# A change to a kernel

A Trainium2 kernel in raw Bass. Each change is traced through the code before it is run; then its result is given, and at the end why.

## The inputs

The reference program's inputs, by name, type and shape:

~~~text
x: float32 [4, 512, 128]
ctx_1024: float32 [4, 77, 128]
mask_BxS2_if1: int32 [4, 77]
mask_BxSxS2_ik1: int32 [4, 512, 77]
mask_Bx1xSxS2_ik1: int32 [4, 1, 512, 77]
L0_xattn_W: float32 [128, 128]
L0_xattn_diagonal: float32 [128]
L0_ffn_w_gate: float32 [128, 8]
L0_ffn_b_gate: float32 [8]
L0_ffn_W1: float32 [8, 128, 512]
L0_ffn_b1: float32 [8, 512]
L0_ffn_W2: float32 [8, 512, 128]
L0_ffn_b2: float32 [8, 128]
L1_xattn_wq: float32 [128, 128]
L1_xattn_bq: float32 [128]
L1_xattn_wk: float32 [128, 128]
L1_xattn_bk: float32 [128]
L1_xattn_wv: float32 [128, 128]
L1_xattn_bv: float32 [128]
L1_xattn_wo: float32 [128, 128]
L1_xattn_bo: float32 [128]
L1_ffn_w_gate: float32 [384, 128]
L1_ffn_w_up: float32 [384, 128]
L1_ffn_w_down: float32 [128, 384]
L2_xattn_w_q: float32 [128, 1024]
L2_xattn_w_k: float32 [128, 1024]
L2_xattn_w_v: float32 [128, 1024]
L2_xattn_w_0: float32 [1024, 128]
L2_xattn_gamma: float32 [128]
L2_xattn_beta: float32 [128]
L2_ffn_router_w: float32 [8, 128]
L2_ffn_w1: float32 [8, 128, 512]
L2_ffn_w2: float32 [8, 512, 128]
L3_xattn_W_out: float32 [128, 128]
L3_xattn_b_out: float32 [128]
L3_ffn_gate_w: float32 [8, 128]
L3_ffn_w1: float32 [8, 512, 128]
L3_ffn_w2: float32 [8, 128, 512]
L3_ffn_w3: float32 [8, 512, 128]
~~~

## The kernel

This version passes the check below. Parts that the changes do not touch are left out, as marked.

~~~python
from contextlib import ExitStack
import numpy as np
import concourse.bass as bass
from concourse import mybir
F32 = mybir.dt.float32
BF16 = mybir.dt.bfloat16
I32 = mybir.dt.int32
U32 = mybir.dt.uint32
ALU = mybir.AluOpType
ACT = mybir.ActivationFunctionType
AX = mybir.AxisListType
RED = bass.bass_isa.ReduceOp
P = 128
D = 128
B, S, J = 4, 512, 77
N = B * S
NT = N // P
TB = NT // B
BANK = 512
H = 16
HD = D // H
HJ = H * J
QH = H // 4
QJ = QH * J
E = 8
F = 512
FC = F // P
# ... lines 28 to 41 stand in the diff
    pass
def ge(eng, sem, value):
    if not (isinstance(value, int) and value <= 0):
        eng.wait_ge(sem, value)
class Chain:
    def __init__(self, sem):
        self.sem, self.n = sem, 0
    def __call__(self, ins):
        ins.then_inc(self.sem, 1)
        self.n = self.n + 1
        return self.n
    def wait(self, eng):
        ge(eng, self.sem, self.n)
class Fetch:
    def __init__(self, sem):
        self.sem, self.n = sem, 0
    def __call__(self, ins):
        ins.then_inc(self.sem, 16)
# ... lines 60 to 71 stand in the diff
                m.dve(dve.bn_stats(m.stats[:, i, :], m.x[:, i, :]))
            m.dve.wait(dve)
            for i in range(NT):
                m.dve(dve.bn_aggr(m.mv[:, i, :], m.stats[:, i, :]))
            m.dve.wait(dve)
# ... lines 77 to 79 left out
            m.dve.wait(dve)
            m.dve(dve.scalar_tensor_tensor(m.nmr[:, :], m.mv[:, :, 0], -1.0, m.rstd[:, :], ALU.mult, ALU.mult))
            m.dve.wait(dve)
# ... lines 83 to 85 left out
            for q in (1, 3):
                dve.wait_ge(m.ln_turned, 4 * k + q + 1)
                dve.tensor_copy(m.xnT[:, q * BANK:(q + 1) * BANK], m.ps[q][:, :]).then_inc(m.ln_copied, 1)
        @block.scalar
# ... lines 90 to 100 stand in the diff
                if i % 4 == 3:
                    ins.then_inc(m.ln_turned, 1)
def load(nc, m, a):
    with nc.Block() as block:
        @block.sync
        def _(sp):
            sp.dma_start(m.x[:, :, :], a["x"].rearrange("b (i p) d -> p (b i) d", p=P)).then_inc(m.loaded, 16)
            sp.dma_start(m.ident[:, :], a["ident"]).then_inc(m.loaded, 16)
            sp.dma_start(m.ctxT[:, :, :], a["ctxT"]).then_inc(m.loaded, 16)
            for r in range(3):
                sp.dma_start(m.ctxT3[:, :, r * J:(r + 1) * J], a["ctxT"]).then_inc(m.loaded, 16)
            for name, tile in m.given.items():
                sp.dma_start(tile[:, :], a[name]).then_inc(m.loaded, 16)
            sp.wait_ge(m.loaded, 16 * (6 + len(m.given)))
        @block.vector
        def _(dve):
            m.dve(dve.memset(m.ones1[:, :], 1.0))
            dve.wait_ge(m.loaded, 16 * (6 + len(m.given)))
            for name in m.narrow:
# ... lines 120 to 126 stand in the diff
    maski = sb("a0_maski", [1, B * J], I32)
    qT = sb("a0_qT", [P, N])
    pr = sb("a0_pr", [P, B, TB, J])
    prT = sb("a0_prT", [J, N])
    mx = sb("a0_mx", [P, B, TB])
    rden = sb("a0_rden", [P, NT])
    ctx_loaded, k_ready, k_done, bias_done, q_ready, q_done, s_ready, sub_done, exp_done, t_ready, t_done, o_ready, x_done = (
        sem("a0_" + n) for n in ("ctx_loaded", "k_ready", "k_done", "bias_done", "q_ready", "q_done", "s_ready", "sub_done",
                                 "exp_done", "t_ready", "t_done", "o_ready", "x_done"))
    with nc.Block() as block:
        @block.sync
        def _(sp):
            sp.dma_start(ctxv[:, :, 0:D], a["ctx"].rearrange("b j d -> j b d")).then_inc(ctx_loaded, 16)
            sp.dma_start(maski[:, :], a["mask0"].rearrange("b j -> (b j)").unsqueeze(0)).then_inc(ctx_loaded, 16)
        @block.tensor
        def _(pe):
            pe.matmul(m.ps[7][:, 0:B * J], m.w0T[:, :], m.ctxT[:, :, :], start=True, stop=True).then_inc(k_ready, 1)
            for s in range(B + 3):
                if s < B:
                    ge(pe, q_done, s - 1)
                    pe.matmul(m.ps[s % 2][:, :], m.w0T[:, :], m.xnT[:, s * S:(s + 1) * S],
                              start=True, stop=True).then_inc(q_ready, 1)
                if 1 <= s <= B:
                    b = s - 1
                    pe.wait_ge(q_done, b + 1)
                    if b == 0:
                        pe.wait_ge(k_done, 1)
# ... lines 154 to 159 left out
                    ins.then_inc(s_ready, 1)
                if 2 <= s <= B + 1:
                    b = s - 2
                    pe.wait_ge(exp_done, b + 1)
# ... lines 164 to 166 left out
                    ins.then_inc(t_ready, 1)
                if 3 <= s:
                    b = s - 3
                    pe.wait_ge(t_done, b + 1)
# ... lines 171 to 179 left out
        def _(dve):
# ... lines 181 to 187 left out
            for s in range(B + 3):
# ... lines 189 to 199 left out
                if 3 <= s:
# ... lines 201 to 205 left out
                    m.dve.wait(dve)
# ... lines 207 to 211 left out
                    m.dve.wait(dve)
                    dve.sem_inc(x_done, 1)
        @block.scalar
        def _(act):
            for s in range(1, B + 2):
                if s <= B:
                    b = s - 1
                    act.wait_ge(sub_done, b + 1)
                    act.activation(pr[:, b, :, :], pr[:, b, :, :], ACT.Exp).then_inc(exp_done, 1)
                if s >= 2:
                    b = s - 2
                    act.wait_ge(t_ready, b + 1)
                    act.copy(prT[:, b * S:(b + 1) * S], m.ps[(4, 7)[b % 2]][0:J, :]).then_inc(t_done, 1)
def moe(nc, m, a, sem, sb, name, blocks, topk, cap, biased, gated, act_fn, x_stage):
# ... lines 226 to 235 left out
    def loads(sp):
        for n, t in weights:
# ... lines 238 to 244 stand in the diff
        sem(f"{name}_{n}") for n in (
        "logits_ready", "shifted", "exped", "sel_ready", "rank_ready", "slots_known", "index_ready", "index_done",
        "table_ready", "xn_out", "xT_ready", "xT_done", "h_ready", "h_act", "h_done", "hT_ready", "hT_done",
        "y_ready", "y_done", "gnow_done", "snow_done", "pool_pass"))
    x_in, scattered = ([sem(f"{name}_{n}{sl}") for sl in range(U)] for n in ("x_in", "scattered"))
    back_in = [sem(f"{name}_back_in{q}") for q in range(B)]
    bt = lambda ap: ap.unsqueeze(1).broadcast_to([P, NT, E])
    be = lambda ap: ap.unsqueeze(2).broadcast_to([P, NT, E])
    wt = [sb(f"{name}_wt{i}", [P, NT]) for i in range(k)]
    btabi = sb(name + "_btabi", [1, G], I32)
    gidx = sb(name + "_gidx", [P, G], U32)
    sidx = sb(name + "_sidx", [P, G], U32)
    pairs_in, pairs_out = a["pairs_in"][0:Q * P, :], a[f"{name}_pairs_out"]
    with ExitStack() as inner:
        tp = lambda n, shape, dt=F32: inner.enter_context(nc.sbuf_tensor(f"{name}_{n}", shape, dt))
        lg, l2 = tp("lg", [P, NT, E]), tp("l2", [P, NT, E])
# ... lines 261 to 277 left out
        with nc.Block() as block:
            @block.sync
            def _(sp):
                for j in range(k):
                    sp.dma_start(pairs_in[j * N:(j + 1) * N, :].rearrange("(i p) d -> p i d", p=P), m.xn[:, :, :]).then_inc(xn_out, 16)
                sp.wait_ge(xn_out, 16 * k)
            @block.tensor
            def _(pe):
                for i in range(NT):
                    ins = pe.matmul(m.ps[0][:, i * E:(i + 1) * E], m.xnT[:, i * P:(i + 1) * P], m.small[name + "_router"][:, :],
                                    start=True, stop=True)
                ins.then_inc(logits_ready, 1)
                pe.wait_ge(sel_ready, 1)
                pe.matmul(m.ps[1][:, 0:P], m.tri[:, :], sel[:, :, :], start=True, stop=True)
                pe.matmul(m.ps[2][:, 0:P], m.onesb[:, :], sel[:, :, :], start=True, stop=True).then_inc(rank_ready, 1)
                for q in range(Q):
                    pe.wait_ge(slots_known, q // NT + 1)
                    ins = pe.matmul(m.ps[3][:, 0:2 * G], rowhot[:, q, :], code[:, q, :, :], start=(q == 0), stop=(q == Q - 1))
                ins.then_inc(index_ready, 1)
            @block.scalar
            def _(act):
                act.wait_ge(shifted, 1)
                sl = tuple([slice(None)] * len(dif.shape))
                act.activation(ex[sl], dif[sl], ACT.Exp).then_inc(exped, 1)
            @block.vector
            def _(dve):
# ... lines 304 to 365 left out
                for j in range(k):
                    own = slice(j * NT, (j + 1) * NT)
                    each = lambda t, n: t.unsqueeze(2).broadcast_to([P, NT, n])
                    row = lambda t, n: t.unsqueeze(1).broadcast_to([P, NT, n])
# ... lines 370 to 408 left out
    with nc.Block() as block:
# ... lines 410 to 503 left out
        def _(dve):
            def body(n, sl):
# ... lines 506 to 530 left out
                if (at := back(n, sl, 3)):
# ... lines 532 to 535 left out
                    dve.wait_ge(y_ready, g + 1)
                    ge(dve, scattered[ss], 16 * nn)
                    if biased:
                        dve.tensor_tensor(yb[:, ss, :], m.ps[7][:, 0:D],
                                          b2[:, bass.ds(e, 1), :].rearrange("p e d -> p (e d)"), ALU.add).then_inc(y_done, 1)
# ... lines 541 to 544 left out
    with nc.Block() as block:
        @block.sync
        def _(sp):
            for q in scattered:
                sp.wait_ge(q, 16 * IT)
            rows = pairs_out.rearrange("(q p) d -> p q d", p=P)
            for b in range(B):
                for j in range(k):
                    tiles = slice(j * NT + b * TB, j * NT + (b + 1) * TB)
                    sp.dma_start(got[:, tiles, :], rows[:, tiles, :]).then_inc(back_in[b], 16)
        @block.vector
        def _(dve):
            if x_stage:
                m.dve(dve.tensor_tensor(m.x[:, :, :], m.x[:, :, :], m.xn[:, :, :], ALU.add))
                m.dve.wait(dve)
            for b in range(B):
                dve.wait_ge(back_in[b], 16 * k)
                for j in range(k):
                    for i in range(b * TB, (b + 1) * TB):
# ... lines 564 to 614 stand in the diff
    with eng.Fori(1, B) as b:
# ... lines 616 to 619 left out
def due(b, t, by):
    while t < by:
        b, t = b - 1, t + TB
    if isinstance(b, int) and not 0 <= b < B:
# ... lines 624 to 641 stand in the diff
    prT = sb(name + "_prT", [P, 2, NC * P])
    mx = sb(name + "_mx", [P, 2, H])
    rden = sb(name + "_rden", [P, 2, H])
    o = sb(name + "_o", [P, 2, D])
    oT = sb(name + "_oT", [P, 2, P])
    if masked:
        maski = sb(name + "_maski", [P, NT, J], I32)
# ... lines 649 to 682 stand in the diff
                    ge(pe, sub_done, i)
                    for r in range(4):
                        ins = pe.matmul(scores[r], qT[:, t * P:(t + 1) * P],
                                        kb[:, bass.ds(at[0], 1), r * QH:(r + 1) * QH, :].rearrange("p b h j -> p (b h j)"),
                                        start=True, stop=not masked)
                    if masked:
                        for r in range(4):
# ... lines 690 to 695 stand in the diff
                    ge(pe, x_done, i)
                    pe.transpose(OB[:, 0:P], o[:, at[1] % 2, :], m.ident[:, :]).then_inc(oT_ready, 1)
                if (at := due(b, t, 2)):
                    i = at[0] * TB + at[1]
# ... lines 700 to 753 stand in the diff
                    dve.wait_ge(pv_ready, i + 1)
                    dve.reciprocal(rden[:, at[1] % 2, :], pv[:, :, HD]).then_inc(rden_done, 1)
                    dve.wait_ge(rden_done, i + 1)
                    dve.tensor_tensor(o[:, at[1] % 2, :].rearrange("p (h e) -> p h e", e=HD), pv[:, :, 0:HD],
                                      rden[:, at[1] % 2, :].unsqueeze(2).broadcast_to([P, H, HD]), ALU.mult).then_inc(o_done, 1)
                if (at := due(b, t, 3)):
                    i = at[0] * TB + at[1]
                    dve.wait_ge(y_ready, i + 1)
                    xi = m.x[:, bass.ds(i, 1), :].rearrange("p i d -> p (i d)")
                    dve.tensor_tensor(xi, xi, OB[:, P:P + D], ALU.add).then_inc(x_done, 1)
            rotate(dve, body, 3)
# ... lines 765 to 796 stand in the diff
    G = sb("a2_G", [P, B, H, J])
    vwf = sb("a2_vwf", [P, B, NC, D])
    y = sb("a2_y", [P, NT, D])
    (w_in, mask_in, k_ready, k_done, g_ready, g_done, mm_ready, mm_done, vw_ready, vw_done, vw_back, q_done,
     s_ready, mask_applied, max_done, sub_done, exp_done, sum_done, rden_done, norm_done, t_ready, t_done,
     pv_ready, y_done, pool_pass, var_done, std_done) = (
        sem("a2_" + n) for n in (
        "w_in", "mask_in", "k_ready", "k_done", "g_ready", "g_done", "mm_ready", "mm_done", "vw_ready", "vw_done",
        "vw_back", "q_done", "s_ready", "mask_applied", "max_done", "sub_done", "exp_done", "sum_done",
        "rden_done", "norm_done", "t_ready", "t_done", "pv_ready", "y_done", "pool_pass", "var_done",
        "std_done"))
    vw_out = [sem(f"a2_vw_out{n}") for n in range(4)]
    m01 = sb("a2_m01", [P, NT, J])
    with ExitStack() as inner:
        tmp = lambda n, shape: inner.enter_context(nc.sbuf_tensor("a2_" + n, shape, F32))
        k2T, M, vw = tmp("k2T", [P, PAIRS, B * J]), tmp("M", [P, H * D]), tmp("vw", [J, B, H * D // 2])
        VH = H * D // 2 // BANK
        with nc.Block() as block:
            @block.sync
            def _(sp):
                for t, src in ((wk, a["a2_wk"]), (wqT, a["a2_wqT"]), (wvT, a["a2_wvT"]), (w0, a["a2_w0"])):
# ... lines 818 to 820 left out
                sp.dma_start(maski[:, :, :], a["mask2"].rearrange("b (i p) j -> p (b i) j", p=P)).then_inc(mask_in, 16)
# ... lines 822 to 828 left out
                rows = a["vw"].rearrange("b h j d -> b (h j) d")
                for b in range(B):
                    full = HJ // P
                    sp.dma_start(vwf[:, b, 0:full, :], rows[b, 0:full * P, :].rearrange("(c p) d -> p c d", p=P)).then_inc(vw_back, 16)
                    sp.dma_start(vwf[0:HJ - full * P, b, full, :], rows[b, full * P:, :]).then_inc(vw_back, 16)
                sp.wait_ge(vw_back, 16 * 2 * B)
            def g_pair(pe, c):
                pe.wait_ge(k_done, c + 1)
                ge(pe, g_done, 2 * c)
                for r in range(2):
                    rows = slice(KH * r, KH * r + KH)
                    pe.matmul(m.ps[2 + r][:, 0:B * J], wqT[rows, c, :], k2T[rows, c, :], start=True, stop=True).then_inc(g_ready, 1)
            @block.tensor
            def _(pe):
                pe.wait_ge(w_in, 96)
                for c in range(PAIRS):
                    ge(pe, k_done, c - 1)
                    pe.matmul(m.ps[c % 2][:, 0:B * J], wk[:, c, :], m.ctxT[:, :, :], start=True, stop=True).then_inc(k_ready, 1)
# ... lines 847 to 849 left out
                for c in range(PAIRS):
                    ge(pe, mm_done, 2 * (c - 1))
                    for r in range(2):
                        rows = slice(KH * r, KH * r + KH)
# ... lines 854 to 876 left out
            def _(act):
                for h in range(H):
                    act.wait_ge(g_ready, h + 1)
                    act.copy(G[:, :, h, :], m.ps[2 + h % 2][:, 0:B * J].rearrange("p (b j) -> p b j", b=B)).then_inc(g_done, 1)
                for n in range(B * 2 * VH):
                    half, q = n // VH, n % VH
                    act.wait_ge(vw_ready, n + 1)
                    if q == 0:
                        ge(act, vw_out[half % 4], 16 * (half // 4))
                    act.copy(vw[:, half % 4, q * BANK:(q + 1) * BANK], m.ps[n % 2][0:J, :]).then_inc(vw_done, 1)
    qT = sb("a2_qT", [P, S])
    SLOTS = 4
    pr = sb("a2_pr", [P, SLOTS, HJ])
    prT = sb("a2_prT", [P, 2, NC * P])
    mx, sm, rden = (sb("a2_" + n, [P, SLOTS, H]) for n in ("mx", "sm", "rden"))
    scores = [m.ps[i][:, 0:QJ] for i in range(4)]
    PV = m.ps[6]
    hj = lambda ap: ap.rearrange("p (h j) -> p h j", h=H)
    wide = lambda ap: ap.unsqueeze(2).broadcast_to([P, H, J])
    with nc.Block() as block:
        @block.gpsimd
        def _(pool):
            def body(b, t):
                if t == 0 and not (isinstance(b, int) and b == B):
                    ge(pool, s_ready, TB * b)
                    pool.sem_inc(pool_pass, 1)
                    pool.tensor_copy(qT[:, :], m.xnT[:, bass.ds(b * S, S)]).then_inc(q_done, 1)
                if (at := due(b, t, 1)):
                    i = at[0] * TB + at[1]
                    pool.wait_ge(rden_done, i + 1)
                    p = hj(pr[:, at[1], :])
                    pool.tensor_tensor(p, p, wide(rden[:, at[1], :]), ALU.mult).then_inc(norm_done, 1)
            rotate(pool, body, 1)
# ... lines 910 to 971 left out
        def _(act):
            def body(b, t):
# ... lines 974 to 977 left out
                if (at := due(b, t, 2)):
                    i = at[0] * TB + at[1]
                    for g, group in enumerate(GROUPS):
# ... lines 981 to 983 left out
                        bank = m.ps[4 + (NG * at[1] + g) % 2]
                        at0 = P * group[0]
                        if len(group) * P + at0 > HJ:
                            c = CHUNKS[group[-1]]
                            full = len(group) - 1
# ... lines 989 to 991 left out
                        else:
                            act.copy(prT[:, at[1] % 2, at0:at0 + len(group) * P], bank[:, 0:len(group) * P]).then_inc(t_done, 1)
            rotate(act, body, 2)
    with nc.Block() as block:
        @block.vector
        def _(dve):
            for i in range(NT):
                m.dve(dve.bn_stats(m.stats[:, i, :], y[:, i, :]))
            m.dve.wait(dve)
            for i in range(NT):
                m.dve(dve.bn_aggr(m.mv[:, i, :], m.stats[:, i, :]))
            m.dve.wait(dve)
# ... lines 1004 to 1006 left out
            m.dve.wait(dve)
            m.dve(dve.reciprocal(m.rstd[:, :], m.std[:, :]))
            m.dve.wait(dve)
            m.dve(dve.scalar_tensor_tensor(m.nmr[:, :], m.mv[:, :, 0], -1.0, m.rstd[:, :], ALU.mult, ALU.mult))
            m.dve.wait(dve)
            for i in range(NT):
                m.dve(dve.tensor_scalar(y[:, i, :], y[:, i, :], m.rstd[:, i:i + 1], m.nmr[:, i:i + 1], ALU.mult, ALU.add))
            m.dve.wait(dve)
            rows = lambda v: v[:, :].unsqueeze(1).broadcast_to([P, NT, D])
            m.dve(dve.tensor_tensor(y[:, :, :], y[:, :, :], rows(gamma), ALU.mult))
            m.dve(dve.tensor_tensor(m.x[:, :, :], m.x[:, :, :], rows(beta), ALU.add))
            m.dve.wait(dve)
            m.dve(dve.tensor_tensor(m.x[:, :, :], m.x[:, :, :], y[:, :, :], ALU.add))
            m.dve.wait(dve)
        @block.scalar
        def _(act):
            act.wait_ge(var_done, 1)
            act.activation(m.std[:, :], m.var[:, :], ACT.Sqrt).then_inc(std_done, 1)
HID = 384
HC = HID // P
# ... lines 1027 to 1033 stand in the diff
    ws, winv = sb("f1_ws", [P, NBLK]), sb("f1_winv", [P, NBLK])
    up, gate, sig = (sb("f1_" + n, [P, HC, N]) for n in ("up", "gate", "sig"))
    (w_in, w_done, wT_ready, wT_done, most_ready, most_done, xq_done, mm_ready, mm_done, up_scaled, gate_done,
     sig_done, up_done, o_done, down_ready, x_done, scale_ready) = (
        sem("f1_" + n) for n in (
        "w_in", "w_done", "wT_ready", "wT_done", "most_ready", "most_done", "xq_done", "mm_ready", "mm_done",
        "up_scaled", "gate_done", "sig_done", "up_done", "o_done", "down_ready", "x_done", "scale_ready"))
    XQ, UP, GATE, G2, OUT = range(5)
    part = sb("f1_part", [P, 5, 12])
    most, over, sc, inv = (sb("f1_" + n, [P, 5]) for n in ("most", "over", "sc", "inv"))
    scug = sb("f1_scug", [P, 1])
    col = lambda t, q: t[:, q:q + 1]
    with nc.Block() as block:
        @block.sync
        def _(sp):
            sp.dma_start(w[:, 0:HC, :], a["f1_up"]).then_inc(w_in, 16)
            sp.dma_start(w[:, HC:2 * HC, :], a["f1_gate"]).then_inc(w_in, 16)
            sp.dma_start(w[:, 2 * HC:3 * HC, :], a["f1_down"]).then_inc(w_in, 16)
        @block.gpsimd
        def _(pool):
            for n, (q, count) in enumerate(((XQ, 1), (UP, 2), (G2, 1), (OUT, 1))):
                pool.wait_ge(most_ready, n + 1)
                pool.partition_all_reduce(over[:, q:q + count], most[:, q:q + count], P, RED.max).then_inc(most_done, 1)
                if n == 1:
                    pool.wait_ge(up_scaled, 1)
                    for c in range(HC):
                        pool.tensor_scalar(up[:, c, :], up[:, c, :], col(inv, UP), MAGIC, ALU.mult, ALU.add).then_inc(up_done, 1)
        @block.tensor
        def _(pe):
# ... lines 1063 to 1068 left out
            for n in range(8 * HC):
                q, mat = n // (2 * HC), n % (2 * HC)
                ge(pe, mm_done, n - 7)
                pe.matmul(m.ps[n % 8][:, :], wT[:, mat, :], m.xnT[:, q * BANK:(q + 1) * BANK], start=True, stop=True).then_inc(mm_ready, 1)
            pe.wait_ge(mm_done, 8 * HC)
            for i in range(NT):
                if i % 4 == 0:
                    pe.wait_ge(o_done, i // 4 + 1)
# ... lines 1077 to 1082 left out
        def _(act):
            for n in range(8 * HC):
                q, mat = n // (2 * HC), n % (2 * HC)
                act.wait_ge(mm_ready, n + 1)
                act.copy((up, gate)[mat // HC][:, mat % HC, q * BANK:(q + 1) * BANK], m.ps[n % 8][:, :]).then_inc(mm_done, 1)
            for c in range(HC):
                act.wait_ge(gate_done, c + 1)
                act.activation(sig[:, c, :], gate[:, c, :], ACT.Sigmoid).then_inc(sig_done, 1)
# ... lines 1091 to 1156 left out
def build(nc, a, upto=8):
    with ExitStack() as ctx:
        def sem(name):
            return ctx.enter_context(nc.semaphore(name))
        def sb(name, shape, dt=F32):
            return ctx.enter_context(nc.sbuf_tensor(name, shape, dt))
        m = Machine()
        m.all_banks = ctx.enter_context(nc.psum_tensor("banks", [P, 8, BANK], F32))
        m.ps = [m.all_banks[:, i, :] for i in range(8)]
        m.x, m.xn = sb("x", [P, NT, D]), sb("xn", [P, NT, D])
        m.xnT = sb("xnT", [P, N])
        m.ident = sb("ident", [P, P])
        m.ctxT = sb("ctxT", [P, B, J])
        m.ctxT3 = sb("ctxT3", [P, B, 3 * J])
        m.ones1 = sb("ones1", [1, P])
        m.stats, m.mv = sb("stats", [P, NT, 6]), sb("mv", [P, NT, 2])
        m.var, m.std, m.rstd, m.nmr = (sb(n, [P, NT]) for n in ("var", "std", "rstd", "nmr"))
        m.small = {n: sb("c_" + n, list(shape), dt) for n, (shape, dt) in SMALL.items()}
# ... lines 1175 to 1178 left out
        m.dve = Chain(sem("dve_chain"))
        m.ln_var, m.ln_std, m.ln_xn, m.ln_turned, m.ln_copied = (sem("ln_" + n) for n in ("var", "std", "xn", "turned", "copied"))
        m.loaded = sem("loaded")
        m.fetch = Fetch(sem("fetched"))
        zeroed, stored = sem("zeroed"), sem("stored")
# ... lines 1184 to 1188 left out
        with nc.Block() as block:
            @block.gpsimd
            def _(pool):
                pool.memset(zero[:, :], 0.0).then_inc(zeroed, 1)
            @block.sync
            def _(sp):
                sp.wait_ge(zeroed, 1)
                sp.dma_start(a["m2_pairs_out"].rearrange("(q p) d -> p q d", p=P),
                             zero[:, :].unsqueeze(1).broadcast_to([P, 2 * NT, D])).then_inc(stored, 16)
                sp.wait_ge(stored, 16)
        def stage(number, f, **kw):
            own = []
            def own_sem(name):
                own.append(nc.alloc_semaphore(name=name))
# ... lines 1203 to 1210 stand in the diff
        for number, (f, kw) in enumerate(STAGES[:upto]):
            stage(number, f, **kw)
        with nc.Block() as block:
            @block.sync
            def _(sp):
                sp.dma_start(a["out"].rearrange("b (i p) d -> p (b i) d", p=P), m.x[:, :, :]).then_inc(stored, 16)
                sp.wait_ge(stored, 32)
GMAX = 40
SMALL = dict(
# ... lines 1220 to 1226 stand in the diff
    restart=((P, E * NT), F32), one8=((P, E), F32),
)
STAGES = [
    (attention0, {}),
    (moe, dict(name="m0", blocks=24, topk=1, cap=0, biased=True, gated=False, act_fn=None, x_stage=False)),
    (attention8, dict(name="a1", scale=HD ** -0.5, projected=True, masked=False)),
# ... lines 1233 to 1238 left out
def arrays(v):
    c = np.ascontiguousarray
    ctx = np.asarray(v["ctx_1024"])
    rows = lambda w, n: c(np.broadcast_to(w, (n,) + w.shape))
    chunked = lambda w: c(w.reshape(w.shape[0], FC, P, D).transpose(0, 2, 1, 3).reshape(w.shape[0], P, FC * D))
    pairs = lambda w: w.reshape(PAIRS, P, D).transpose(1, 0, 2)
    def vmask():
        k = np.zeros((P, NC, CH), np.float32)
        for n, ch in enumerate(CHUNKS):
# ... lines 1248 to 1250 left out
    def split3(value):
        parts, rest = [], np.float32(value)
        for _ in range(3):
            parts.append((np.array([rest]).view(np.uint32) & 0xffff0000).view(np.float32)[0])
            rest = np.float32(rest - parts[-1])
        return np.broadcast_to(np.array(parts, np.float32)[:, None], (3, QJ))
    o = dict(
        x=v["x"], ctx=ctx, ctxT=c(ctx.transpose(2, 0, 1)), mask0=v["mask_BxS2_if1"],
        w0T=c(v["L0_xattn_W"].T), diag0=c(v["L0_xattn_diagonal"].reshape(P, 1)),
        m0_router=v["L0_ffn_w_gate"], m0_rbias=rows(v["L0_ffn_b_gate"], P),
        m0_w1=v["L0_ffn_W1"], m0_w2=chunked(v["L0_ffn_W2"]),
        m0_b1=c(np.broadcast_to(v["L0_ffn_b1"][:, None, :], (E, P, F))),
# ... lines 1263 to 1270 stand in the diff
        f1_up=v["L1_ffn_w_up"].reshape(HC, P, D).transpose(1, 0, 2), f1_gate=v["L1_ffn_w_gate"].reshape(HC, P, D).transpose(1, 0, 2),
# ... lines 1272 to 1275 left out
        vmask=vmask(), qmask=(np.arange(P)[:, None] // HD == np.arange(H)).astype(np.float32),
        identb=np.eye(P, dtype=np.float32), ones3=np.ones((3, P), np.float32), neps=split3(-EPS2),
        ident=np.eye(P, dtype=np.float32), tri=np.triu(np.ones((P, P), np.float32), 1), onesb=np.ones((P, P), np.float32),
# ... lines 1279 to 1284 left out
def kernel(**inputs):
# ... lines 1286 to 1292 left out
    a["vw"] = nc.dram_tensor("value_rows", (B, H, J, D), F32, kind="Internal").ap()
# ... lines 1294 to 1299 left out
~~~

## The check

Each version is built for the chip and then run in the instruction-level simulator with its race detector on. The run must end, and the outputs must be finite and agree with the reference within bounds. A version can fail by a data race, a semaphore race, a deadlock, NaN or inf, wrong values, a read of memory that it has not written, or a refusal by the build. The simulator fills memory that was never written with NaN and refuses most reads of bytes that still belong to an earlier tile.

## Change 1, to the kernel above

~~~diff
--- before.py
+++ after.py
@@ -28,14 +28,13 @@
 LN_EPS = 1e-5
 MASKED = -1e20
 MAGIC = 1.5 * 2.0 ** 23
+CH = (P - 2) // J + 2
 class Chunk:
     def __init__(self, at):
         self.at, self.width = at, min(P, HJ - at)
-        self.row, self.h0 = at % J, at // J
-        self.heads = (at + self.width - 1) // J - self.h0 + 1
+        self.row, self.h0 = at % J, min(at // J, H - CH)
 CHUNKS = [Chunk(at) for at in range(0, HJ, P)]
 NC = len(CHUNKS)
-CH = max(c.heads for c in CHUNKS)
 GROUPS = [range(g, min(g + 4, NC)) for g in range(0, NC, 4)]
 NG = len(GROUPS)
 class Machine:
@@ -60,12 +59,18 @@
         self.n = self.n + 1
     def wait(self, eng):
         eng.wait_ge(self.sem, 16 * self.n)
-def layer_norm(nc, m, k, loads=None):
+def nothing(engine):
+    pass
+def layer_norm(nc, m, k, loads=nothing, pe_work=nothing, act_work=nothing, pool_work=nothing):
     with nc.Block() as block:
-        if loads is not None:
+        if loads is not nothing:
             @block.sync
             def _(sp):
                 loads(sp)
+        if pool_work is not nothing:
+            @block.gpsimd
+            def _(pool):
+                pool_work(pool)
         @block.vector
         def _(dve):
             for i in range(NT):
@@ -90,11 +95,13 @@
         def _(act):
             act.wait_ge(m.ln_var, k + 1)
             act.activation(m.std[:, :], m.var[:, :], ACT.Sqrt).then_inc(m.ln_std, 1)
+            act_work(act)
             for q in (0, 2):
                 act.wait_ge(m.ln_turned, 4 * k + q + 1)
                 act.copy(m.xnT[:, q * BANK:(q + 1) * BANK], m.ps[q][:, :]).then_inc(m.ln_copied, 1)
         @block.tensor
         def _(pe):
+            pe_work(pe)
             for i in range(NT):
                 pe.wait_ge(m.ln_xn, NT * k + i + 1)
                 ins = pe.transpose(m.ps[i // 4][:, i % 4 * P:i % 4 * P + P], m.xn[:, i, :], m.ident[:, :])
@@ -120,7 +127,7 @@
                 m.dve(dve.tensor_copy(m.small[name][:, :], m.given[name][:, :]))
             m.dve.wait(dve)
 def attention0(nc, m, a, sem, sb):
-    yield None
+    yield ()
     kT = sb("a0_kT", [P, B, J])
     ctxv = sb("a0_ctxv", [J, B, D + 1])
     madd = sb("a0_madd", [1, B * J])
@@ -238,7 +245,7 @@
             dst = t[:, :, :, :].rearrange("p e c d -> p e (c d)") if n == "w2" else t[:, :, :]
             for half in (slice(0, E // 2), slice(E // 2, E)):
                 m.fetch(sp.dma_start(dst[:, half, :], a[f"{name}_{n}"][half, :, :].rearrange("e p f -> p e f")))
-    yield loads
+    yield (loads,)
     fetched = m.fetch.n
     (logits_ready, shifted, exped, sel_ready, rank_ready, slots_known, index_ready, index_done, table_ready, xn_out,
      xT_ready, xT_done, h_ready, h_act, h_done, hT_ready, hT_done, y_ready, y_done, gnow_done, snow_done, pool_pass) = (
@@ -564,51 +571,49 @@
                         m.dve(dve.scalar_tensor_tensor(m.x[:, i, :], got[:, j * NT + i, :], wt[j][:, i:i + 1], m.x[:, i, :],
                                                        ALU.mult, ALU.add))
                     m.dve.wait(dve)
-def context_heads(nc, m, a, sem, sb, name, keys, values, projected, kbias, vbias):
-    kT = sb(name + "_kT", [P, B, J]) if projected else m.ctxT
+def context_heads(m, sem, sb, name, keys, kbias, values, vbias):
+    kT = sb(name + "_kT", [P, B, J]) if keys is not None else m.ctxT
     kb = sb(name + "_kb", [P, B, H, J])
     vf = sb(name + "_vf", [P, B, NC, CH * (HD + 1)])
-    k_ready, k_biased, kb_done, v_ready, zeroed = (
-        sem(f"{name}_{n}") for n in ("k_ready", "k_biased", "kb_done", "v_ready", "zeroed"))
-    with nc.Block() as block:
-        @block.vector
-        def _(dve):
-            for b in range(B):
-                dve.memset(m.ps[b][:, 0:NC * CH * HD], 0.0).then_inc(zeroed, 1)
-            if projected:
-                dve.wait_ge(k_ready, 1)
-                dve.tensor_scalar(kT[:, :, :], m.ps[7][:, 0:B * J].rearrange("p (b j) -> p b j", b=B),
-                                  kbias[:, 0:1], None, ALU.add).then_inc(k_biased, 1)
-            for b in range(B):
-                out = vf[:, b, :, :].rearrange("p c (h e) -> p (c h) e", e=HD + 1)
-                mask = m.small["vmask"][:, :]
-                dve.wait_ge(v_ready, b + 1)
-                m.dve(dve.tensor_tensor(out[:, :, 0:HD], m.ps[b][:, 0:NC * CH * HD].rearrange("p (c e) -> p c e", e=HD),
-                                        mask.unsqueeze(2).broadcast_to([P, NC * CH, HD]), ALU.mult))
-                m.dve(dve.tensor_copy(out[:, :, HD], mask))
-            m.dve.wait(dve)
-        @block.gpsimd
-        def _(pool):
-            if projected:
-                pool.wait_ge(k_biased, 1)
-            for b in range(B):
-                pool.tensor_tensor(kb[:, b, :, :], kT[:, b, :].unsqueeze(1).broadcast_to([P, H, J]),
-                                   m.small["qmask"][:, :].unsqueeze(2).broadcast_to([P, H, J]), ALU.mult).then_inc(kb_done, 1)
-            pool.wait_ge(kb_done, B)
-        @block.tensor
-        def _(pe):
-            if projected:
-                pe.matmul(m.ps[7][:, 0:B * J], keys[:, :], m.ctxT[:, :, :], start=True, stop=True).then_inc(k_ready, 1)
-            for b in range(B):
-                pe.wait_ge(zeroed, b + 1)
-                for n, c in enumerate(CHUNKS):
-                    o = m.ps[b][0:c.width, n * CH * HD:n * CH * HD + c.heads * HD]
-                    cols = slice(c.h0 * HD, (c.h0 + c.heads) * HD)
-                    ins = pe.matmul(o, m.ctxT3[:, b, c.row:c.row + c.width], values[:, cols], start=True, stop=not projected)
-                    if projected:
-                        ins = pe.matmul(o, m.ones1[0:1, 0:c.width], vbias[0:1, cols], start=False, stop=True)
-                ins.then_inc(v_ready, 1)
-    return kb, vf
+    vraw = sb(name + "_vraw", [P, B, NC * CH * HD])
+    k_ready, k_done, kb_done, v_ready, v_copied, v_biased, vf_done = (
+        sem(f"{name}_{n}") for n in ("k_ready", "k_done", "kb_done", "v_ready", "v_copied", "v_biased", "vf_done"))
+    def pe_work(pe):
+        if keys is not None:
+            pe.matmul(m.ps[6][:, 0:B * J], keys[:, :], m.ctxT[:, :, :], start=True, stop=True).then_inc(k_ready, 1)
+        for b in range(B):
+            ge(pe, v_copied, b - 1)
+            for n, c in enumerate(CHUNKS):
+                ins = pe.matmul(m.ps[4 + b % 2][:, n * CH * HD:(n + 1) * CH * HD], m.ctxT3[:, b, c.row:c.row + P],
+                                values[:, c.h0 * HD:(c.h0 + CH) * HD], start=True, stop=True)
+            ins.then_inc(v_ready, 1)
+    def act_work(act):
+        if keys is not None:
+            act.wait_ge(k_ready, 1)
+            act.copy(kT[:, :, :], m.ps[6][:, 0:B * J].rearrange("p (b j) -> p b j", b=B)).then_inc(k_done, 1)
+        for b in range(B):
+            act.wait_ge(v_ready, b + 1)
+            act.copy(vraw[:, b, :], m.ps[4 + b % 2][:, 0:NC * CH * HD]).then_inc(v_copied, 1)
+    def pool_work(pool):
+        if keys is not None:
+            pool.wait_ge(k_done, 1)
+            pool.tensor_scalar(kT[:, :, :], kT[:, :, :], kbias[:, 0:1], None, ALU.add).then_inc(k_done, 1)
+            pool.wait_ge(k_done, 2)
+        mask = m.small["vmask"][:, :]
+        for b in range(B):
+            pool.tensor_tensor(kb[:, b, :, :], kT[:, b, :].unsqueeze(1).broadcast_to([P, H, J]),
+                               m.small["qmask"][:, :].unsqueeze(2).broadcast_to([P, H, J]), ALU.mult).then_inc(kb_done, 1)
+            out = vf[:, b, :, :].rearrange("p c (h e) -> p (c h) e", e=HD + 1)
+            pool.wait_ge(v_copied, b + 1)
+            if vbias is not None:
+                pool.tensor_tensor(vraw[:, b, :], vraw[:, b, :], vbias[:, :], ALU.add).then_inc(v_biased, 1)
+                pool.wait_ge(v_biased, b + 1)
+            pool.tensor_tensor(out[:, :, 0:HD], vraw[:, b, :].rearrange("p (c e) -> p c e", e=HD),
+                               mask.unsqueeze(2).broadcast_to([P, NC * CH, HD]), ALU.mult).then_inc(vf_done, 1)
+            pool.tensor_copy(out[:, :, HD], mask).then_inc(vf_done, 1)
+        pool.wait_ge(kb_done, B)
+        pool.wait_ge(vf_done, 2 * B)
+    return kb, vf, pe_work, act_work, pool_work
 def rotate(eng, body, lag):
     for t in range(TB):
         body(0, t)
@@ -624,18 +629,18 @@
         return None
     return b, t - by
 def attention8(nc, m, a, sem, sb, name, scale, projected, masked):
-    yield None
     if projected:
-        keys, values, wo, bo = m.small["wkT"], m.small["wvT"], m.small["woT"], m.small["bo"]
-        kb, vf = context_heads(nc, m, a, sem, sb, name, keys, values, True, m.small["bk"], m.small["bv"])
+        kb, vf, *work = context_heads(m, sem, sb, name, m.small["wkT"], m.small["bk"], m.small["wvT"], m.small["bv"])
+        wo, bo = m.small["woT"], m.small["bo"]
     else:
+        kb, vf, *work = context_heads(m, sem, sb, name, None, None, m.ident, None)
         wo, bo = m.small["woutT"], m.small["bout"]
-        kb, vf = context_heads(nc, m, a, sem, sb, name, None, m.ident, False, None, None)
-    (q_ready, q_done, s_ready, sub_done, exp_done, t_ready, t_done, pv_ready, o_done, oT_ready,
-     oT_done, y_ready, x_done, max_done, rden_done, mask_in, pool_pass, mask_done) = (
+    yield nothing, *work
+    (q_ready, q_biased, q_done, s_ready, sub_done, exp_done, t_ready, t_done, pv_ready, o_done, oT_ready,
+     oT_done, y_ready, x_biased, x_done, max_done, rden_done, mask_in, pool_pass, mask_done) = (
         sem(f"{name}_{n}") for n in (
-        "q_ready", "q_done", "s_ready", "sub_done", "exp_done", "t_ready", "t_done", "pv_ready",
-        "o_done", "oT_ready", "oT_done", "y_ready", "x_done", "max_done", "rden_done", "mask_in",
+        "q_ready", "q_biased", "q_done", "s_ready", "sub_done", "exp_done", "t_ready", "t_done", "pv_ready",
+        "o_done", "oT_ready", "oT_done", "y_ready", "x_biased", "x_done", "max_done", "rden_done", "mask_in",
         "pool_pass", "mask_done"))
     qT = sb(name + "_qT", [P, S])
     pr = sb(name + "_pr", [P, 2, HJ])
@@ -649,34 +654,31 @@
         madd = sb(name + "_madd", [P, NT, J], BF16)
     scores = [m.ps[i][:, 0:QJ] for i in range(4)]
     PV, OB = m.ps[6], m.ps[7]
-    def tbank(g):
-        return m.ps[4 + g % 2]
+    LATE = NG - 1
     with nc.Block() as block:
         if masked:
             @block.sync
             def _(sp):
                 sp.dma_start(maski[:, :, :], a["mask3"].rearrange("b (i p) j -> p (b i) j", p=P)).then_inc(mask_in, 16)
-        if not projected:
-            @block.gpsimd
-            def _(pool):
-                def prepare(b):
-                    ge(pool, s_ready, TB * b)
-                    pool.sem_inc(pool_pass, 1)
-                    pool.tensor_copy(qT[:, :], m.xnT[:, bass.ds(b * S, S)]).then_inc(q_done, 1)
+        @block.gpsimd
+        def _(pool):
+            def prepare(b):
+                ge(pool, s_ready, TB * b)
+                pool.sem_inc(pool_pass, 1)
+                pool.tensor_copy(qT[:, :], m.xnT[:, bass.ds(b * S, S)]).then_inc(q_done, 1)
+            if not projected:
                 prepare(0)
-                with pool.Fori(1, B) as b:
-                    prepare(b)
+            pool.tensor_tensor(m.x[:, :, :], m.x[:, :, :], bo[:, :].unsqueeze(1).broadcast_to([P, NT, D]), ALU.add).then_inc(x_biased, 1)
+            if projected:
+                pool.wait_ge(q_biased, B - 1)
+            with pool.Fori(1, B) as b:
+                prepare(b)
         @block.tensor
         def _(pe):
-            def project_q(b):
-                ge(pe, x_done, TB * b - 3)
-                pe.matmul(OB[:, :], m.small["wqT"][:, :], m.xnT[:, bass.ds(b * S, S)], start=True, stop=True).then_inc(q_ready, 1)
             def body(b, t):
                 if (at := due(b, t, 0)):
                     i = at[0] * TB + at[1]
                     if t == 0:
-                        if projected:
-                            project_q(b)
                         pe.wait_ge(q_done, at[0] + 1)
                         if masked:
                             ge(pe, mask_done, 1)
@@ -690,6 +692,19 @@
                             ins = pe.matmul(scores[r], m.small["identb"][:, :],
                                             madd[:, bass.ds(i, 1), :].broadcast_to([P, QH, J]), start=False, stop=True)
                     ins.then_inc(s_ready, 1)
+                def turn(groups):
+                    if (at := due(b, t, 1)):
+                        i = at[0] * TB + at[1]
+                        if 0 in groups:
+                            pe.wait_ge(exp_done, i + 1)
+                        for g in groups:
+                            ge(pe, t_done, NG * i + g - 1)
+                            for n, ch in enumerate(GROUPS[g]):
+                                c = CHUNKS[ch]
+                                ins = pe.transpose(m.ps[4 + (NG * at[1] + g) % 2][0:c.width, n * P:(n + 1) * P],
+                                                   pr[:, at[1] % 2, c.at:c.at + c.width], m.ident[:, :])
+                            ins.then_inc(t_ready, 1)
+                turn(range(LATE))
                 if (at := due(b, t, 3)):
                     i = at[0] * TB + at[1]
                     pe.wait_ge(o_done, i + 1)
@@ -700,54 +715,48 @@
                     pe.wait_ge(t_done, NG * (i + 1))
                     ge(pe, o_done, i)
                     for n, c in enumerate(CHUNKS):
-                        ins = pe.matmul(PV[:, c.h0 * 9:(c.h0 + c.heads) * 9], prT[0:c.width, at[1] % 2, n * P:(n + 1) * P],
-                                        vf[0:c.width, bass.ds(at[0], 1), n, 0:c.heads * 9].rearrange("p b e -> p (b e)"),
+                        ins = pe.matmul(PV[:, c.h0 * 9:(c.h0 + CH) * 9], prT[0:c.width, at[1] % 2, n * P:(n + 1) * P],
+                                        vf[0:c.width, bass.ds(at[0], 1), n, :].rearrange("p b e -> p (b e)"),
                                         start=(n == 0), stop=(n == NC - 1), skip_group_check=True)
                     ins.then_inc(pv_ready, 1)
+                turn([LATE])
                 if (at := due(b, t, 3)):
                     i = at[0] * TB + at[1]
                     pe.wait_ge(oT_done, i + 1)
-                    pe.matmul(OB[:, P:P + D], oT[:, at[1] % 2, :], wo[:, :], start=True, stop=False)
-                    pe.matmul(OB[:, P:P + D], m.ones1[0:1, :], bo[0:1, :], start=False, stop=True).then_inc(y_ready, 1)
-                if (at := due(b, t, 1)):
-                    i = at[0] * TB + at[1]
-                    pe.wait_ge(exp_done, i + 1)
-                    for g, group in enumerate(GROUPS):
-                        ge(pe, t_done, NG * i + g - 1)
-                        for n, ch in enumerate(group):
-                            c = CHUNKS[ch]
-                            ins = pe.transpose(m.ps[4 + (NG * at[1] + g) % 2][0:c.width, n * P:(n + 1) * P],
-                                               pr[:, at[1] % 2, c.at:c.at + c.width], m.ident[:, :])
-                        ins.then_inc(t_ready, 1)
+                    pe.matmul(OB[:, P:P + D], oT[:, at[1] % 2, :], wo[:, :], start=True, stop=True).then_inc(y_ready, 1)
+            if projected:
+                for b in range(B):
+                    pe.matmul(m.ps[b][:, :], m.small["wqT"][:, :], m.xnT[:, b * S:(b + 1) * S], start=True, stop=True).then_inc(q_ready, 1)
+                pe.wait_ge(q_biased, B - 1)
             rotate(pe, body, 3)
         @block.vector
         def _(dve):
+            if projected:
+                for b in range(B):
+                    dve.wait_ge(q_ready, b + 1)
+                    q = qT[:, :] if b == 0 else m.xnT[:, b * S:(b + 1) * S]
+                    dve.tensor_scalar(q, m.ps[b][:, :], m.small["bq"][:, 0:1], None, ALU.add).then_inc(q_biased if b else q_done, 1)
             if masked:
                 dve.wait_ge(mask_in, 16)
                 m.dve(dve.tensor_scalar(madd[:, :, :], maski[:, :, :], 0.0, MASKED, ALU.is_equal, ALU.mult))
                 m.dve.wait(dve)
                 dve.sem_inc(mask_done, 1)
+            dve.wait_ge(x_biased, 1)
             bank4 = m.all_banks[:, 0:4, 0:QJ].rearrange("p r (h j) -> p r h j", h=QH)
             def body(b, t):
                 if (at := due(b, t, 0)):
                     i = at[0] * TB + at[1]
-                    if projected and t == 0:
-                        dve.wait_ge(q_ready, b + 1)
-                        ge(dve, s_ready, TB * b)
-                        dve.tensor_scalar(qT[:, :], OB[:, :], m.small["bq"][:, 0:1], None, ALU.add).then_inc(q_done, 1)
                     dve.wait_ge(s_ready, i + 1)
                     dve.tensor_reduce(mx[:, t % 2, :], bank4, AX.X, ALU.max).then_inc(max_done, 1)
-                if (at := due(b, t, 3)):
-                    i = at[0] * TB + at[1]
-                    dve.wait_ge(oT_ready, i + 1)
-                    dve.tensor_copy(oT[:, at[1] % 2, :], OB[:, 0:P]).then_inc(oT_done, 1)
-                if (at := due(b, t, 0)):
-                    i = at[0] * TB + at[1]
                     dve.wait_ge(max_done, i + 1)
                     ge(dve, t_ready, NG * (i - 1))
                     dve.tensor_tensor(pr[:, t % 2, :].rearrange("p (r h j) -> p r h j", r=4, h=QH), bank4,
                                       mx[:, t % 2, :].rearrange("p (r h) -> p r h", r=4).unsqueeze(3).broadcast_to([P, 4, QH, J]),
                                       ALU.subtract).then_inc(sub_done, 1)
+                if (at := due(b, t, 3)):
+                    i = at[0] * TB + at[1]
+                    dve.wait_ge(oT_ready, i + 1)
+                    dve.tensor_copy(oT[:, at[1] % 2, :], OB[:, 0:P]).then_inc(oT_done, 1)
                 if (at := due(b, t, 2)):
                     i = at[0] * TB + at[1]
                     pv = PV[:, 0:H * 9].rearrange("p (h e) -> p h e", e=9)
@@ -765,32 +774,34 @@
         @block.scalar
         def _(act):
             def body(b, t):
+                def copy(groups):
+                    if (at := due(b, t, 1)):
+                        i = at[0] * TB + at[1]
+                        for g in groups:
+                            group = GROUPS[g]
+                            act.wait_ge(t_ready, NG * i + g + 1)
+                            if g == 0:
+                                ge(act, pv_ready, i - 1)
+                            bank, at0 = m.ps[4 + (NG * at[1] + g) % 2], P * group[0]
+                            full = sum(CHUNKS[ch].width == P for ch in group)
+                            ins = act.copy(prT[:, at[1] % 2, at0:at0 + full * P], bank[:, 0:full * P])
+                            if full < len(group):
+                                width = CHUNKS[group[-1]].width
+                                ins = act.copy(prT[0:width, at[1] % 2, at0 + full * P:at0 + full * P + P],
+                                               bank[0:width, full * P:full * P + P])
+                            ins.then_inc(t_done, 1)
+                copy(range(LATE))
                 if (at := due(b, t, 0)):
                     i = at[0] * TB + at[1]
                     act.wait_ge(sub_done, i + 1)
                     act.activation(pr[:, t % 2, :], pr[:, t % 2, :], ACT.Exp, scale=scale).then_inc(exp_done, 1)
-                if (at := due(b, t, 1)):
-                    i = at[0] * TB + at[1]
-                    for g, group in enumerate(GROUPS):
-                        act.wait_ge(t_ready, NG * i + g + 1)
-                        if g == 0:
-                            ge(act, pv_ready, i - 1)
-                        bank = m.ps[4 + (NG * at[1] + g) % 2]
-                        at0 = P * group[0]
-                        if len(group) * P + at0 > HJ:
-                            c = CHUNKS[group[-1]]
-                            full = len(group) - 1
-                            act.copy(prT[:, at[1] % 2, at0:at0 + full * P], bank[:, 0:full * P])
-                            act.copy(prT[0:c.width, at[1] % 2, at0 + full * P:at0 + full * P + P],
-                                     bank[0:c.width, full * P:full * P + P]).then_inc(t_done, 1)
-                        else:
-                            act.copy(prT[:, at[1] % 2, at0:at0 + len(group) * P], bank[:, 0:len(group) * P]).then_inc(t_done, 1)
+                copy([LATE])
             rotate(act, body, 1)
 EPS2 = 1e-6
 KH = 64
 PAIRS = H // 2
 def attention64(nc, m, a, sem, sb):
-    yield None
+    yield ()
     wk, wqT, wvT, w0 = (sb("a2_" + n, [P, PAIRS, P]) for n in ("wk", "wqT", "wvT", "w0"))
     gamma, beta = sb("a2_gamma", [P, D]), sb("a2_beta", [P, D])
     maski = sb("a2_maski", [P, NT, J], I32)
@@ -1027,7 +1038,7 @@
 QMAX = 2.0 ** 15 - 1
 TINY = 1e-12
 def ffn1(nc, m, a, sem, sb):
-    yield None
+    yield ()
     w = sb("f1_w", [P, 3 * HC, P])
     wT = sb("f1_wT", [P, 3 * HC, P])
     NBLK = 3 * HC * 4
@@ -1203,8 +1214,7 @@
                 return own[-1]
             with ExitStack() as inner:
                 steps = f(nc, m, a, own_sem, lambda name, shape, dt=F32: inner.enter_context(nc.sbuf_tensor(name, shape, dt)), **kw)
-                loads = next(steps)
-                layer_norm(nc, m, number, loads)
+                layer_norm(nc, m, number, *next(steps))
                 for _ in steps:
                     pass
             nc.clear_and_free_semaphores(own)
@@ -1220,7 +1230,7 @@
     w0T=((P, P), F32), diag0=((P, 1), F32), m0_router=((P, E), F32), m0_rbias=((P, E), F32),
     m2_router=((P, E), F32), m3_router=((P, E), F32),
     wqT=((P, P), F32), wkT=((P, P), F32), wvT=((P, P), F32), woT=((P, P), F32), bq=((P, 1), F32), bk=((P, 1), F32),
-    bv=((1, P), F32), bo=((1, P), F32), woutT=((P, P), F32), bout=((1, P), F32),
+    bv=((P, NC * CH * HD), F32), bo=((P, P), F32), woutT=((P, P), F32), bout=((P, P), F32),
     vmask=((P, NC * CH), F32), qmask=((P, H), F32), identb=((P, P), BF16), ones3=((3, P), BF16), neps=((3, QJ), BF16),
     tri=((P, P), BF16), onesb=((P, P), BF16), iota8=((P, E), F32), iota128=((P, NT), F32), iotag=((P, GMAX), F32), iotar=((P, P), F32),
     tile1=((P, 2 * NT), F32), part=((P, 1), F32),
@@ -1263,8 +1273,8 @@
         m0_b2=c(np.broadcast_to(v["L0_ffn_b2"][:, None, :], (E, P, D))),
         m2_router=c(v["L2_ffn_router_w"].T), m3_router=c(v["L3_ffn_gate_w"].T),
         wqT=c(v["L1_xattn_wq"].T), wkT=c(v["L1_xattn_wk"].T), wvT=c(v["L1_xattn_wv"].T), woT=c(v["L1_xattn_wo"].T),
-        bq=v["L1_xattn_bq"][:, None], bk=v["L1_xattn_bk"][:, None], bv=v["L1_xattn_bv"][None], bo=v["L1_xattn_bo"][None],
-        woutT=c(v["L3_xattn_W_out"].T), bout=v["L3_xattn_b_out"][None], mask3=v["mask_Bx1xSxS2_ik1"][:, 0],
+        bq=v["L1_xattn_bq"][:, None], bk=v["L1_xattn_bk"][:, None], bv=rows(np.concatenate([v["L1_xattn_bv"][c.h0 * HD:(c.h0 + CH) * HD] for c in CHUNKS]), P), bo=rows(v["L1_xattn_bo"], P),
+        woutT=c(v["L3_xattn_W_out"].T), bout=rows(v["L3_xattn_b_out"], P), mask3=v["mask_Bx1xSxS2_ik1"][:, 0],
         mask2=v["mask_BxSxS2_ik1"], a2_wk=v["L2_xattn_w_k"].reshape(D, PAIRS, P),
         a2_wqT=pairs(v["L2_xattn_w_q"].T), a2_wvT=pairs(v["L2_xattn_w_v"].T), a2_w0=pairs(v["L2_xattn_w_0"]),
         a2_gamma=rows(v["L2_xattn_gamma"], P), a2_beta=rows(v["L2_xattn_beta"], P),
~~~

### Trace

1. The hunks, in order.
- `CH` becomes `(P - 2) // J + 2`, `h0` is capped at `H - CH`, and `heads` is gone.
- `layer_norm` takes `pe_work`, `act_work` and `pool_work`. Its block gains a gpsimd part.
- `attention0`, `moe`, `attention64` and `ffn1` yield tuples.
- `context_heads` loses its own block and returns closures. PSUM is `ps[4]`, `ps[5]`, `ps[6]`, with a new tile `vraw` and semaphores `k_done`, `v_copied`, `v_biased`, `vf_done`.
- `attention8`: gpsimd adds the output bias into `m.x`, the queries are projected up front in `ps[0..3]`, and `q_biased` and `x_biased` are new.
- The PE order is `turn(range(LATE))`, OB transpose, PV, `turn([LATE])`, y. DVE moves the oT copy after the subtract. ACT splits its copies around Exp.
- `bv`, `bo`, `bout` get 128 partitions, in SMALL and in `arrays`.

2. Chunk numbers. HJ = 1232, NC = 10, CH = 126//77+2 = 3, the old maximum (at=128 spans heads 1 to 3). The cap is 13. At 1024, h0 = 13. At 1152, 1152//77 = 14 becomes 13, with row 74 and width 80. The value slice 13*8:16*8 ends at 128, within `values`. The PV slice 117:144 ends at H*9 = 144. Does `row:row + P` leave ctxT3? The largest possible end is 76+128 = 204 of 231. In bounds.

3. Does the mask follow the moved h0? Rows of chunk 9 belong to heads 14 and 15, now at places 1 and 2. `vmask` fills `k` of `(P, NC, CH)` in lines left out, so whether it subtracts `ch.h0` is not visible. If it used `(ch.row + r)//J`, chunk 9 would be added to heads 13 and 14 and the values would be wrong. This stays open as a residual risk. The same holds for a left-out use of `heads`; the printed uses are all rewritten.

4. Values in `pe_work`. Each matmul writes 24 columns at n*24, ten of them 240 columns, all 128 partitions, each with `start=True`. Does a later start spoil an earlier chunk? The Trainium skill (PSUM page) says it clears bits over the bank, not data; none of these groups accumulates, so the data stands. `act.copy` reads columns 0:240, all written, so the old memset is not needed. The removed `zeroed` waits and increments go together.

5. Bank reuse in `pe_work`. b=0 uses bank 4 and b=1 bank 5, without a wait. b=2 waits `v_copied >= 1` (copy of b=0) and b=3 waits 2 (copy of b=1). The keys use bank 6 and the layer norm's transposes banks 0 to 3. No bank is shared while being read.

6. Can the layer-norm block lock? PE stops at b=2 for ACT's copy. ACT first waits `ln_var`, which comes from DVE's statistics without PE. ACT then takes `k_ready` and `v_ready` 1 and 2, which PE issued without waiting, and releases `v_copied`. PE finishes b=3, then the transposes wait on `ln_xn`. DVE needs `ln_std`, which ACT issued before `act_work`. ACT's `ln_turned` waits come after `act_work`. The chain runs forward.

7. The gpsimd part. `k_done >= 1` can be met only by ACT, since Pool's own increment follows that wait; `k_done >= 2` needs both. `kT` is then read for kb. `vraw` for b waits `v_copied >= b+1`, is biased in place, waits `v_biased >= b+1`, and is multiplied into columns 0:8 of each nine while the copy fills column 8: disjoint bytes, and every byte of vf is written. No operand is PSUM, as GpSimd requires. The last waits are `kb_done >= 4` and `vf_done >= 8`, against 4 and 8 increments.

8. Bias shapes. `bv` concatenates ten slices of 24 = 240, equal to `vraw[:, b, :]`. The comprehension's `c` is local, so `rows` still sees `ascontiguousarray`. `bo` and `bout` are (128,128), matching `(P, P)`. The load count is `6 + len(m.given)`, unchanged in number. Growth is 3840 bytes for vraw in one stage and 448 for bv; the other totals cannot be formed.

9. Query projection. PE fills banks 0..3 from its four xnT slices. DVE waits `q_ready >= b+1` and writes qT (b=0) or slice b of xnT in place. Is slice b still being read? Only matmul b reads it, and `q_ready` counts it complete. PE waits `q_biased >= 3` and then `q_done >= 1` before scores write banks 0..3. All four bank reads are covered.

10. `q_done` now has two incrementers in the projected case. DVE gives 1. Pool waits `q_biased` 3, then `s_ready >= 4` for b=1, which PE reaches only after its wait for `q_done >= 1`. So the first wait can be met only by DVE. For b=1, 2, 3 Pool overwrites qT after `s_ready` 4, 8, 12, when all scores of the earlier batch are complete, and PE waits `q_done` 2, 3, 4. Ordered.

11. `m.x`. Pool adds the bias and increments `x_biased`; DVE waits for it before the body whose third-lag step updates `m.x`. Does Pool wait for anything that waits for it? The addition precedes the `q_biased` wait, and DVE's projection precedes its `x_biased` wait. No cycle. The y matmul alone now has start and stop, with the bias counted once.

12. Rotation, NG = 3, LATE = 2. PE trip i: scores i (`sub_done >= i`), turn 0 and 1 of i-1, OB transpose i-3, PV i-2, turn 2 of i-1, y i-3. Trip 1: turn of tile 0 needs `exp_done` 1; group 1 needs t_done 0 and group 2 needs t_done 1. Trip 5: groups 0, 1, 2 of tile 4 need t_done 11, 12, 13, so the bank's previous copy is done each time. ACT trip 4 gives copies 9 and 10 (counts 10, 11), Exp of 4, then count 12; trip 5 gives 13 without needing turn 2. PV of tile 3 needs 12, already available. PE's group 2 does not need Exp of 5.

13. Slots on trip 5. DVE subtract of tile 5 overwrites pr slot 1 after `t_ready >= 12`, all groups of tile 3. ACT's group 0 of tile 4 overwrites prT slot 0 after `pv_ready >= 3`, which covers PV of tile 2. PV of tile 3 waits `o_done >= 3`, so DVE has left bank 6. The OB transpose of tile 2 waits `x_done >= 2`, and its y waits `oT_done >= 3`; DVE reaches that copy after the subtract, whose scores PE already issued. Bank 7 alternates strictly.

14. Same-engine DVE pairs. The subtract now directly follows the maximum, with `max_done >= i+1` between. o of tile i-2 reuses the slot of i-4, whose transpose was waited through `oT_ready` a trip earlier. oT of i-3 reuses i-5's slot, whose y was waited before its x update.

15. Tail, b = 4: t=0 handles tile 15's turns, tile 14's PV and tile 13's output; t=1 PV 15 and output 14; t=2 output 15. ACT's lag of 1 copies groups 0, 1, 2 of tile 15, so t_done reaches 48 = NG*16, the last PV wait. For PV, the start at n=0 clears the bank's bits, so columns whose first contribution is a masked zero are overwritten, then accumulated.

16. Weighing. No printed line gives a race, cycle or unwritten read. The riskiest new access is DVE's in-place write of xnT, closed by `dve.wait_ge(q_ready, b + 1)` against PE and `pool.wait_ge(q_biased, B - 1)` towards Pool. The mask of the last chunk is an unseen dependency; a fault there would be wrong values. The forecast is that the version passes.

Verdict before the run: it passes the check (chance of passing: 82 in 100).

### Result

The version failed with a semaphore race.

~~~text
SemaphoreRace: PE (I-3119) increments semaphore 110:a1_k_ready from 0 to 1 but is not ordered after Pool (I-3004), which cleared it: on hardware the increment may land before that and be discarded.
~~~

## Trying a fix

The message says that PE (I-3119) raises `a1_k_ready`, semaphore 110, from 0 to 1, unordered after Pool's clearing (I-3004). `stage` ends with `nc.clear_and_free_semaphores(own)`, so stage m0's semaphores can be handed to a1. Before the change, PE raised `k_ready` in `context_heads`' own block, after the whole layer-norm block; the end of that block likely ordered PE behind Pool. The change calls `pe_work(pe)` first in that very block, and its key matmul waits for nothing. ACT's early `k_ready` and `v_ready` waits are equally exposed, and a3's `v_ready` increment too. One repair is to order every engine after the clear before any stage semaphore is touched. A short block right after the clear serves all stages; a wait before one matmul would leave ACT open.

~~~diff
--- before.py
+++ after.py
@@ -1219,4 +1219,8 @@
                     pass
             nc.clear_and_free_semaphores(own)
+            with nc.Block() as block:
+                @block.sync
+                def _(sp):
+                    sp.wait_ge(zeroed, 1)
         for number, (f, kw) in enumerate(STAGES[:upto]):
             stage(number, f, **kw)
~~~

The added block stands between Pool's clear and the next layer norm. The earlier version relied on a block between the same two points, even one without a Pool part, so its end likely joins all engines. The wait on `zeroed` is already met, since that count reaches 1 before the stages, so it cannot lock. No tile or semaphore is added. The remaining risks are that block ordering, which no printed line shows, and the left-out rows of `vmask`. Chance of passing: 85 in 100.

The patched version passed the check.

The run confirms that a block between the clear and the next layer norm removes the reported race; the patched version was not run on a chip. It cures the fault but adds more order than needed: all stages get the block, though among the printed ones only `attention8` hands its own semaphores to `layer_norm`. The early work stays. That the block's end joins the engines, and the name a3, were guesses beyond the printed lines. The block that the earlier version relied on did not stand between the same two points: it was the layer-norm block itself, between the clear and the first use of a semaphore that `context_heads` made.

## Why change 1 failed

A semaphore number may be raised again only by work ordered after its clearing. The rule comes from the message; the Trainium skill's overview says that engines run in parallel and synchronise only through semaphores. Before the change, only shared semaphores such as `ln_xn` and `fetched` were used during `layer_norm`. On a chip a discarded increment would leave `act.wait_ge(k_ready, 1)` waiting for ever (not run).

The trace in hindsight. No step visited the stage boundary. Step 6 asked whether the layer-norm block can lock and closed with "The chain runs forward"; step 7 counted increments of `k_done` and `vf_done`. Both assumed that each new semaphore holds a settled zero when its first increment arrives. Step 16 then concluded that "No printed line gives a race".

The printed code showed otherwise. In the diff, `yield None` stood before `context_heads` and the new `yield nothing, *work` stands after it, so stage-owned semaphores moved into the block right behind the clear. Step 1 listed the closures and `pe_work` but not the moved yield of `attention8`, and no later step took up the lifetime of the semaphores.

The mask doubt of steps 3 and 16 did not come true: the patched version keeps the `h0` cap and passed. The counts of steps 9, 10 and 12 hold.

To carry over. When work moves earlier, past a block that ordered it after a point where semaphores are cleared and their numbers reused, find for each engine's first increment of a stage-owned semaphore what orders it after the clear.
